# A change to a kernel

A Trainium2 kernel in raw Bass. Each change is traced through the code before it is run; then its result is given, and at the end why.

## The inputs

From the reference program:

~~~python
kernel_name = 'mk_cond_resid_d1_seqx_r4_ac04f9'
~~~

The reference program's inputs, by name, type and shape:

~~~text
x: float32 [32, 64, 1024]
cond_512: float32 [32, 128]
L0_cond_weights: float32 [4, 64, 64, 3]
L0_cond_biases: float32 [4, 64]
L0_cond_mod_w: float32 [4, 64, 128]
L0_cond_mod_b: float32 [4, 64]
~~~

## The kernel

This version passes the check below.

~~~python
from contextlib import ExitStack
import concourse.bass as bass
from concourse import mybir
F32 = mybir.dt.float32
F32R = mybir.dt.float32r
ACT = mybir.ActivationFunctionType
ALU = mybir.AluOpType
AX_X = mybir.AxisListType.X
P = 128
PASSES = ((0, 0), (0, 1), (1, 0))
BLUR = (1, 3, 3, 1)
BLURS = (1, 6, 15, 20, 15, 6, 1)
V_S0, V_A0, V_B0, V_E1, V_E2, V_D3, V_C, V_SB1, V_SB2, NVEC = range(10)
def modulated_conv_kernel(nc, x, cond, weights, biases, mod_w, mod_b, out):
    B, C, L = x.shape
    LAYERS, _, _, K = weights.shape
    STYLE = cond.shape[1]
    PAIRS = B // 2
    HALF = L // 2
    SCALE2 = 1.0 / (C * K * K)
    SCALE = float(SCALE2 ** 0.5)
    EPS = 1e-8
    BP = B + 2
    XW = L + 12
    NXS = HALF + 6
    NJ = (HALF + 4) // 2
    NM = HALF - 2
    NR, NA, NF, NH = 3, 2, 5, 7
    EDGE = 3
    ctx = ExitStack()
    with ctx:
        def sb(name, shape, dt=F32):
            return ctx.enter_context(nc.sbuf_tensor(name, shape, dt))
        def ps(name, shape):
            return ctx.enter_context(nc.psum_tensor(name, shape, F32))
        def sem(name):
            return ctx.enter_context(nc.semaphore(name))
        def per_slot(make, name, *a):
            return [make(f"{name}{s}", *a) for s in range(2)]
        ident = sb("ident", [P, P])
        wn = sb("wn", [C, LAYERS, C, K])
        mwn = sb("mwn", [P, 2, STYLE])
        cn = sb("cn", [B, STYLE])
        bn = sb("bn", [LAYERS, 2, C])
        biases2 = sb("biases2", [P, 2, LAYERS])
        mbias, bias = biases2[:, 0], biases2[:, 1]
        mwT = sb("mwT", [P, LAYERS, 2, C])
        cT = sb("cT", [P, B])
        style = sb("style", [P, LAYERS, B])
        style2 = sb("style2", [P, LAYERS, B])
        wsq = sb("wsq", [C, LAYERS, C, K])
        wsum = sb("wsum", [C, LAYERS, C])
        wsumT = sb("wsumT", [C, LAYERS, 2, C])
        dt_ = sb("dt_", [P, LAYERS, B])
        dq = sb("dq", [P, LAYERS, B])
        dr = sb("dr", [P, LAYERS, B])
        da = sb("da", [P, LAYERS, B])
        dm = sb("dm", [P, LAYERS, B])
        vec = sb("vec", [P, NVEC, BP])
        coef = sb("coef", [C, len(BLURS) + len(BLUR), 1])
        prod = sb("prod", [C, K, len(BLURS), C])
        blur1 = sb("blur1", [C, 2 * NF, C])
        blur = sb("blur", [C, 2, 6, C])
        F_st = sb("F_st", [P, NF, C])
        V_st = sb("V_st", [P, 2, P])
        V_hl = sb("V_hl", [P, 2, 2, P], F32R)
        G_mv = sb("G_mv", [P, NA, C])
        w0T = sb("w0T", [P, K, C])
        w0_st = sb("w0_st", [P, 2, P])
        sqrt_warm = sb("sqrt_warm", [P, 1])
        w0_hl = sb("w0_hl", [P, 2, 2, P], F32R)
        y_st = sb("y_st", [C, 6, C])
        z_st = sb("z_st", [P, 3, P])
        o_st = sb("o_st", [P, 3, C])
        xe = sb("xe", [C, 2, B, 8])
        xse = sb("xse", [C, 2, B, 8])
        x0e = sb("x0e", [C, 2, B, 7])
        ye = sb("ye", [P, 2, B, 6])
        ze = sb("ze", [P, 2, B, 5])
        yc = sb("yc", [P, B])
        zc = sb("zc", [P, B])
        oe = sb("oe", [C, B, 2, EDGE])
        xin = [per_slot(sb, f"xin{par}_", [P, XW]) for par in range(2)]
        xs = per_slot(sb, "xs", [P, 2, NXS], F32R)
        xr = [per_slot(sb, f"xr{par}_", [C, L]) for par in range(2)]
        x0f = per_slot(sb, "x0f", [P, 2, NJ])
        x0 = per_slot(sb, "x0", [P, 2, 2 * NJ], F32R)
        A_sb = sb("A_sb", [P, 2, NA, 2, C], F32R)
        R_sb = per_slot(sb, "R_sb", [P, NR, C])
        H_hl = sb("H_hl", [P, 2, NH, C], F32R)
        H_st = per_slot(sb, "H_st", [P, 2, NH + 1, C], F32R)
        ot = per_slot(sb, "ot", [C, L])
        p_l0 = per_slot(ps, "p_l0", [P, 2, 512])
        p_out = per_slot(ps, "p_out", [P, 512])
        p_R = ps("p_R", [P, 512])
        p_H = ps("p_H", [P, 512])
        padded = sem("padded")
        zeroed = sem("zeroed")
        ident_made = sem("ident_made")
        w_loaded = sem("w_loaded")
        mw_loaded = sem("mw_loaded")
        cond_loaded = sem("cond_loaded")
        b_loaded = sem("b_loaded")
        e_loaded = sem("e_loaded")
        x_loaded = [per_slot(sem, f"x_loaded{par}_") for par in range(2)]
        put = {n: sem(f"put_{n}") for n in ("styleT", "w0T", "w2T", "wsumT", "style", "demod", "GT", "FT", "oT",
                                            "x0e", "ye", "ze", "oe", "zc", "oc")}
        coef_made = sem("coef_made")
        blur_step = sem("blur_step")
        blurred = {n: sem(f"blurred_{n}") for n in ("1_twice", "3", "1")}
        copied = {n: sem(f"copied_{n}") for n in ("styleT", "w0_st", "w0T", "wsumT", "V_st", "w0h", "G_mv", "F_st", "Vh", "w2T", "o_st")}
        made = {n: sem(f"made_{n}") for n in ("wsum", "style2", "dt", "s0", "vec", "V", "w0l", "y_st",
                                              "zc", "xse", "x0e", "ye", "ze", "yc", "c", "oe")}
        dve_step = sem("dve_step")
        act_step = sem("act_step")
        sqrt_done = sem("sqrt_done")
        xh_made = per_slot(sem, "xh_made")
        xl_made = per_slot(sem, "xl_made")
        xr_made = per_slot(sem, "xr_made")
        l0_done = per_slot(sem, "l0_done")
        x0_evac = per_slot(sem, "x0_evac")
        x0h_made = per_slot(sem, "x0h_made")
        x0l_made = per_slot(sem, "x0l_made")
        Ah_made = per_slot(sem, "Ah_made")
        Al_made = per_slot(sem, "Al_made")
        R_done = sem("R_done")
        R_evac = per_slot(sem, "R_evac")
        H_done = sem("H_done")
        Hh_made = sem("Hh_made")
        Hl_made = sem("Hl_made")
        H_placed = per_slot(sem, "H_placed")
        main_done = per_slot(sem, "main_done")
        out_made = per_slot(sem, "out_made")
        edge_put = per_slot(sem, "edge_put")
        stored = per_slot(sem, "stored")
        def wait(eng, s, value):
            if not isinstance(value, int) or value > 0:
                eng.wait_ge(s, value)
        def col(v, n, lo=0, hi=P):
            return vec[lo:hi, v, bass.ds(n, 1)]
        block = ctx.enter_context(nc.Block())
        @block.gpsimd
        def _(pool):
            pool.memset(ident[:], 0.0).then_inc(zeroed, 1)
            pool.wait_ge(zeroed, 1)
            pool.affine_select(out=ident[:], in_=ident[:], compare_op=ALU.not_equal, fill=1.0, base=0,
                               pattern=[[-1, P]], channel_multiplier=1).then_inc(ident_made, 1)
            for j, v in enumerate(BLURS + BLUR):
                pool.memset(coef[:, j], float(v)).then_inc(coef_made, 1)
            for t in (blur1, blur, z_st, xe, x0e, ye, ze):
                pool.memset(t[:], 0.0).then_inc(zeroed, 1)
            count = 8
            for s in range(2):
                for rows, block in ((slice(0, C), NH), (slice(C, P), 0)):
                    pool.wait_ge(zeroed, count)
                    pool.memset(H_st[s][rows, :, block, :].bitcast(F32), 0.0).then_inc(zeroed, 1)
                    count += 1
            pool.wait_ge(zeroed, count)
            pool.wait_ge(w_loaded, 16)
            pool.wait_ge(coef_made, len(BLURS + BLUR))
            n_step = 0
            for dst, layer, j0, n, name in ((blur1[:], 1, 0, len(BLURS), "1_twice"),
                                            (blur[:, 1], 3, len(BLURS), len(BLUR), "3"),
                                            (blur[:, 0], 1, len(BLURS), len(BLUR), "1")):
                for k in range(K):
                    pool.tensor_tensor(prod[:, k, 0:n], wn[:, layer, :, k].unsqueeze(1).to_broadcast([C, n, C]),
                                       coef[:, j0:j0 + n].to_broadcast([C, n, C]), ALU.mult).then_inc(blur_step, 1)
                    n_step += 1
                for k in range(K):
                    pool.wait_ge(blur_step, n_step)
                    pool.tensor_tensor(dst[:, k:k + n], dst[:, k:k + n], prod[:, k, 0:n], ALU.add)\
                        .then_inc(blurred[name] if k == K - 1 else blur_step, 1)
                    n_step += k < K - 1
                pool.wait_ge(blurred[name], 1)
                if name == "1_twice":
                    pool.wait_ge(made["s0"], 1)
                    pool.wait_ge(e_loaded, 32)
                    for side in range(2):
                        pool.tensor_tensor(xse[:, side], xe[:, side],
                                           vec[0:C, V_S0, 0:B].unsqueeze(2).to_broadcast([C, B, 8]), ALU.mult)\
                            .then_inc(made["xse"], 1)
            pool.wait_ge(made["oe"], 1)
            def put_edges(p):
                for s in range(2):
                    wait(pool, stored[s], 16 * p)
                    n = p * 2 + s
                    pool.tensor_copy(ot[s][:, 0:EDGE], oe[:, bass.ds(n, 1), 0, :].rearrange("c a n -> c (a n)"))\
                        .then_inc(edge_put[s], 1)
                    pool.tensor_copy(ot[s][:, L - EDGE:L], oe[:, bass.ds(n, 1), 1, :].rearrange("c a n -> c (a n)"))\
                        .then_inc(edge_put[s], 1)
            put_edges(0)
            with pool.Fori(1, PAIRS) as p:
                put_edges(p)
        @block.sync
        def _(sp):
            sp.dma_start(mwn[:], mod_w.rearrange("(t l) c s -> (l c) t s", t=2)).then_inc(mw_loaded, 16)
            sp.dma_start(cn[:], cond).then_inc(cond_loaded, 16)
            sp.dma_start(wn[:], weights.rearrange("l o i k -> o l i k")).then_inc(w_loaded, 16)
            sp.dma_start(bn[:, 0, :], mod_b).then_inc(b_loaded, 16)
            sp.dma_start(bn[:, 1, :], biases).then_inc(b_loaded, 16)
            def load(s, p, par):
                n = p * 2 + s
                wait(sp, xl_made[s], p - 1)
                wait(sp, xr_made[s], p - 1)
                src = x[bass.ds(n, 1), :, :].rearrange("a c l -> (a c) l")
                sp.dma_start(xin[par][s][0:C, 2:2 + L], src).then_inc(x_loaded[par][s], 16)
                sp.dma_start(xin[par][s][C:P, 1:1 + L], src).then_inc(x_loaded[par][s], 16)
            def place_H(p):
                wait(sp, Hl_made, p + 1)
                wait(sp, main_done[1], p)
                sp.dma_start(H_st[1][0:C, :, 0:NH, :].bitcast(F32), H_hl[C:P].bitcast(F32)).then_inc(H_placed[1], 16)
                sp.dma_start(H_st[1][C:P, :, 1:NH + 1, :].bitcast(F32), H_hl[C:P].bitcast(F32)).then_inc(H_placed[1], 16)
            def store(s, p):
                n = p * 2 + s
                wait(sp, out_made[s], 2 * (p + 1))
                wait(sp, edge_put[s], 2 * (p + 1))
                dst = out[bass.ds(n, 1), :, :].rearrange("a c l -> (a c) l")
                sp.dma_start(dst, ot[s][:]).then_inc(stored[s], 16)
            sp.wait_ge(padded, 8)
            load(0, 0, 0)
            load(1, 0, 0)
            load(0, 1, 1)
            load(1, 1, 1)
            sp.wait_ge(zeroed, 5)
            sp.dma_start(xe[:, 0, :, 1:8], x[:, :, 0:7].rearrange("b c n -> c b n")).then_inc(e_loaded, 16)
            sp.dma_start(xe[:, 1, :, 0:7], x[:, :, L - 7:L].rearrange("b c n -> c b n")).then_inc(e_loaded, 16)
            place_H(0)
            def turn(p, par):
                load(0, p + 2, par)
                store(0, p)
                load(1, p + 2, par)
                place_H(p + 1)
                store(1, p)
            load(0, 2, 0)
            load(1, 2, 0)
            place_H(1)
            store(0, 0)
            store(1, 0)
            turn(1, 1)
            with sp.Fori(1, PAIRS // 2 - 1) as i:
                turn(i * 2, 0)
                turn(i * 2 + 1, 1)
            p = PAIRS - 2
            store(0, p)
            place_H(p + 1)
            store(1, p)
            for s in range(2):
                store(s, PAIRS - 1)
            for s in range(2):
                sp.wait_ge(stored[s], 16 * PAIRS)
        @block.tensor
        def _(pe):
            pe.wait_ge(ident_made, 1)
            pe.wait_ge(mw_loaded, 16)
            pe.wait_ge(cond_loaded, 16)
            for t in range(2):
                pe.transpose(p_l0[0][:, 0, t * P:(t + 1) * P], mwn[:, t, :], ident[:])
            pe.transpose(p_l0[0][:, 0, 2 * P:2 * P + B], cn[:], ident[0:B, 0:B]).then_inc(put["styleT"], 1)
            pe.wait_ge(w_loaded, 16)
            def taps_transposed(l, c0):
                for k in range(K):
                    for h in range(2):
                        ins = pe.matmul(p_out[0][h * C:(h + 1) * C, c0 + k * C:c0 + (k + 1) * C], wn[:, l, :, k],
                                        ident[0:C, 0:C], start=True, stop=True)
                return ins
            taps_transposed(0, 0).then_inc(put["w0T"], 1)
            pe.wait_ge(copied["styleT"], 1)
            for l in range(LAYERS):
                ins = pe.matmul(p_l0[0][:, 1, l * B:(l + 1) * B], mwT[:, l].rearrange("p a c -> p (a c)"), cT[:],
                                start=True, stop=True)
            pe.wait_ge(b_loaded, 32)
            for j in range(2):
                b0 = LAYERS * B + j * LAYERS
                for h in range(2):
                    ins = pe.matmul(p_l0[0][h * C:(h + 1) * C, 1, b0:b0 + LAYERS], bn[:, j, :],
                                    ident[0:LAYERS, 0:LAYERS], start=True, stop=True)
            ins.then_inc(put["style"], 1)
            pe.wait_ge(made["wsum"], 1)
            for l in range(LAYERS):
                ins = pe.transpose(p_l0[1][0:C, 0, l * C:(l + 1) * C], wsum[:, l, :], ident[0:C, 0:C])
            ins.then_inc(put["wsumT"], 1)
            pe.wait_ge(zeroed, 2)
            for h, block, k in ((0, 0, 2), (1, 0, None), (0, 1, 0), (1, 1, 1)):
                c0 = block * C
                ins = pe.matmul(p_out[1][h * C:(h + 1) * C, c0:c0 + C], wn[:, 3, :, 0 if k is None else k],
                                blur1[:, 2 * NF - 1] if k is None else ident[0:C, 0:C], start=True, stop=True)
            ins.then_inc(put["GT"], 1)
            pe.wait_ge(copied["wsumT"], 1)
            pe.wait_ge(made["style2"], 1)
            for l in range(LAYERS):
                ins = pe.matmul(p_l0[1][:, 1, l * B:(l + 1) * B], wsumT[:, l].rearrange("p a c -> p (a c)"),
                                style2[0:C, l, :], start=True, stop=True)
            ins.then_inc(put["demod"], 1)
            def compose_R(p):
                for s in range(2):
                    wait(pe, Al_made[s], p + 1)
                    wait(pe, R_evac[s], p)
                for q, (a, b) in enumerate(PASSES):
                    for st in range(2):
                        ins = pe.matmul(p_R[:, st * 2 * C:(st + NA) * 2 * C], V_hl[:, a, st, :],
                                        A_sb[:, b].rearrange("p a s c -> p (a s c)"),
                                        start=(q == 0 and st == 0), stop=(q == 2 and st == 1),
                                        skip_group_check=True)
                ins.then_inc(R_done, 1)
            def compose_H(p):
                wait(pe, Hl_made, p)
                wait(pe, R_evac[0], p + 1)
                wait(pe, R_evac[1], p + 1)
                for c in range(NF):
                    for s in range(2):
                        ins = pe.matmul(p_H[s * C:(s + 1) * C, c * C:(c + NR) * C], F_st[:, c, :],
                                        R_sb[s][:].rearrange("p a c -> p (a c)"), start=(c == 0), stop=(c == NF - 1),
                                        skip_group_check=True)
                ins.then_inc(H_done, 1)
            def layer0(s, p):
                wait(pe, xl_made[s], p + 1)
                wait(pe, x0_evac[s], p)
                for bank in range(2):
                    for q, (a, b) in enumerate(PASSES):
                        for st in range(2):
                            e0 = bank * NJ + st
                            ins = pe.matmul(p_l0[s][:, bank, 0:NJ], w0_hl[:, a, st, :], xs[s][:, b, e0:e0 + NJ],
                                            start=(q == 0 and st == 0), stop=(q == 2 and st == 1))
                ins.then_inc(l0_done[s], 1)
            def main(s, p):
                if s == 0:
                    wait(pe, H_placed[0], 2 * (p + 1))
                else:
                    wait(pe, H_placed[1], 32 * (p + 1))
                wait(pe, x0l_made[s], p + 1)
                wait(pe, out_made[s], 2 * p)
                for q, (a, b) in enumerate(PASSES):
                    for t in range(4):
                        blk = NH - 1 - 2 * t
                        ins = pe.matmul(p_out[s][:, 0:NM],
                                        H_st[s][:, a, blk:blk + 2, :].rearrange("p a c -> p (a c)"),
                                        x0[s][:, b, t:t + NM], start=(q == 0 and t == 0), stop=(q == 2 and t == 3))
                ins.then_inc(main_done[s], 1)
            pe.wait_ge(made["w0l"], 1)
            pe.wait_ge(made["style2"], 1)
            pe.wait_ge(copied["styleT"], 1)
            layer0(0, 0)
            pe.wait_ge(made["dt"], 1)
            layer0(1, 0)
            pe.wait_ge(blurred["1_twice"], 1)
            for m in range(NF):
                ins = pe.transpose(p_H[:, m * C:(m + 1) * C],
                                   blur1[:, 2 * m:2 * m + 2, :].rearrange("p t i -> p (t i)"), ident[0:C, 0:C])
            ins.then_inc(put["FT"], 1)
            pe.wait_ge(copied["w0T"], 1)
            taps_transposed(2, K * C).then_inc(put["w2T"], 1)
            pe.wait_ge(made["V"], 1)
            compose_R(0)
            pe.wait_ge(copied["w2T"], 1)
            pe.wait_ge(made["yc"], 1)
            for k in range(3):
                ins = pe.matmul(p_out[0][:, 0:B], z_st[:, k, :], yc[:], start=(k == 0), stop=(k == 2))
            ins.then_inc(put["zc"], 1)
            pe.wait_ge(copied["F_st"], 1)
            compose_H(0)
            pe.wait_ge(blurred["3"], 1)
            pe.wait_ge(copied["G_mv"], 1)
            for m in range(3):
                ins = pe.transpose(p_out[1][:, (NA + m) * C:(NA + m + 1) * C],
                                   blur[:, 1, 2 * m:2 * m + 2, :].rearrange("p t i -> p (t i)"), ident[0:C, 0:C])
            ins.then_inc(put["oT"], 1)
            compose_R(1)
            pe.wait_ge(made["zc"], 1)
            pe.wait_ge(copied["o_st"], 1)
            for k in range(3):
                ins = pe.matmul(p_out[1][0:C, 0:B], o_st[:, k, :], zc[:], start=(k == 0), stop=(k == 2))
            ins.then_inc(put["oc"], 1)
            layer0(0, 1)
            pe.wait_ge(zeroed, 12)
            p_e = p_l0[1][:, 0]
            def edge_x0():
                pe.wait_ge(made["xse"], 2)
                pe.wait_ge(x0_evac[1], 1)
                for k in range(K):
                    for side in range(2):
                        ins = pe.matmul(p_e[side * C:(side + 1) * C, 0:B * 6], w0T[0:C, k, :],
                                        xse[:, side, :, k:k + 6], start=(k == 0), stop=(k == K - 1),
                                        skip_group_check=True)
                ins.then_inc(put["x0e"], 1)
            def edge_y():
                pe.wait_ge(made["x0e"], 1)
                pe.wait_ge(made["y_st"], 1)
                for k in range(K):
                    c = 4 - 2 * k
                    ins = pe.matmul(p_e[:, 0:2 * B * 5], y_st[:, c:c + 2, :].rearrange("p a c -> p (a c)"),
                                    x0e[:, :, :, k:k + 5], start=(k == 0), stop=(k == K - 1))
                ins.then_inc(put["ye"], 1)
            def edge_z():
                pe.wait_ge(made["ye"], 1)
                pe.wait_ge(Hl_made, 2)
                for k in range(3):
                    ins = pe.matmul(p_H[:, 0:2 * B * 4], z_st[:, k, :], ye[:, :, :, k:k + 4],
                                    start=(k == 0), stop=(k == 2))
                ins.then_inc(put["ze"], 1)
            def edge_out():
                pe.wait_ge(made["ze"], 1)
                for k in range(3):
                    for side in range(2):
                        ins = pe.matmul(p_H[side * C:(side + 1) * C, 0:B * EDGE], o_st[:, k, :],
                                        ze[:, side, :, k:k + EDGE], start=(k == 0), stop=(k == 2),
                                        skip_group_check=True)
                ins.then_inc(put["oe"], 1)
            def turn(p):
                main(0, p)
                compose_R(p + 1)
                layer0(0, p + 1)
                compose_H(p + 1)
                main(1, p)
                layer0(1, p + 1)
            edge_x0()
            main(0, 0)
            edge_y()
            compose_H(1)
            pe.wait_ge(made["c"], 1)
            main(1, 0)
            edge_z()
            layer0(1, 1)
            edge_out()
            with pe.Fori(1, PAIRS - 1) as p:
                turn(p)
            main(0, PAIRS - 1)
            main(1, PAIRS - 1)
        @block.scalar
        def _(act):
            def copy(o, a, signal=act_step):
                act.activation(o, a, ACT.Copy).then_inc(signal, 1)
            act.wait_ge(padded, 1)
            act.activation(sqrt_warm[:], xin[0][0][:, 0:1], ACT.Sqrt)
            act.wait_ge(put["styleT"], 1)
            copy(cT[:], p_l0[0][:, 0, 2 * P:2 * P + B])
            for h in range(2):
                copy(mwT[:, :, h, :], p_l0[0][:, 0, 0:2 * P].rearrange("p (l c) -> p l c", c=C),
                     copied["styleT"] if h else act_step)
            act.wait_ge(padded, 9)
            act.wait_ge(put["w0T"], 1)
            wT = p_out[0][:, 0:3 * C].rearrange("p (k c) -> p k c", c=C)
            copy(w0_st[0:C, 0, 0:C], wT[0:C, 0])
            copy(w0_st[C:P, 0, 0:C], wT[C:P, 1])
            copy(w0_st[C:P, 0, C:P], wT[C:P, 0])
            copy(w0_st[0:C, 1, 0:C], wT[0:C, 2])
            copy(w0_st[0:C, 1, C:P], wT[0:C, 1])
            copy(w0_st[C:P, 1, C:P], wT[C:P, 2], copied["w0_st"])
            act.wait_ge(copied["w0_st"], 1)
            copy(w0_hl[:, 0], w0_st[:], copied["w0h"])
            copy(w0T[:], wT, copied["w0T"])
            act.wait_ge(put["wsumT"], 1)
            for h in range(2):
                copy(wsumT[:, :, h, :], p_l0[1][0:C, 0, 0:LAYERS * C].rearrange("p (l c) -> p l c", c=C),
                     copied["wsumT"] if h else act_step)
            def split_x(s, p, par, use):
                wait(act, x_loaded[par][s], 32 * (use + 1))
                wait(act, l0_done[s], p)
                act.activation(xs[s][:, 0, 0:NXS - 1], xin[par][s][:, 0:2 * NXS - 2:2], ACT.Copy,
                               scale=col(V_S0, p * 2 + s)).then_inc(xh_made[s], 1)
            def make_A(s, p):
                wait(act, R_done, p)
                act.activation(A_sb[:, 0, :, s], G_mv[:], ACT.Copy, scale=col(V_E2, p * 2 + s)).then_inc(Ah_made[s], 1)
            def evac_R(s, p):
                wait(act, R_done, p + 1)
                wait(act, H_done, p)
                act.activation(R_sb[s][:], p_R[:, 0:NR * 2 * C].rearrange("p (a s c) -> p a s c", s=2, c=C)[:, :, s],
                               ACT.Copy, scale=col(V_E1, p * 2 + s)).then_inc(R_evac[s], 1)
            def evac_x0(s, p):
                wait(act, l0_done[s], p + 1)
                wait(act, x0l_made[s], p)
                n = p * 2 + s
                act.activation(x0f[s][:], p_l0[s][:, :, 0:NJ], ACT.Identity, scale=col(V_A0, n),
                               bias=col(V_B0, n)).then_inc(x0_evac[s], 1)
            def evac_H(p):
                wait(act, H_done, p + 1)
                wait(act, H_placed[0], 2 * p)
                wait(act, H_placed[1], 32 * p)
                act.activation(H_hl[:, 0], p_H[:, 0:NH * C].rearrange("p (a c) -> p a c", c=C), ACT.Copy)\
                   .then_inc(Hh_made, 1)
            def residual(s, p, par):
                wait(act, out_made[s], 2 * (p - 1))
                act.activation(xr[par][s][:], xin[par][s][0:C, 2:2 + L], ACT.Identity, bias=col(V_C, p * 2 + s, 0, C))\
                   .then_inc(xr_made[s], 1)
            act.wait_ge(made["s0"], 1)
            split_x(0, 0, 0, 0)
            split_x(1, 0, 0, 0)
            act.wait_ge(put["GT"], 1)
            copy(G_mv[:], p_out[1][:, 0:NA * C].rearrange("p (a c) -> p a c", c=C), copied["G_mv"])
            act.wait_ge(w_loaded, 16)
            act.wait_ge(padded, 11)
            V = [wn[:, 2, :, K - 1 - b] for b in range(K)]
            copy(V_st[0:C, 0, 0:C], V[0])
            copy(V_st[C:P, 0, 0:C], V[1])
            copy(V_st[C:P, 0, C:P], V[0])
            copy(V_st[0:C, 1, 0:C], V[2])
            copy(V_st[0:C, 1, C:P], V[1])
            copy(V_st[C:P, 1, C:P], V[2], copied["V_st"])
            act.wait_ge(made["dt"], 1)
            act.activation(dq[:], dt_[:], ACT.Sqrt).then_inc(sqrt_done, 1)
            act.wait_ge(copied["V_st"], 1)
            copy(V_hl[:, 0], V_st[:], copied["Vh"])
            act.wait_ge(made["vec"], 1)
            act.wait_ge(copied["G_mv"], 1)
            make_A(0, 0)
            make_A(1, 0)
            evac_x0(0, 0)
            act.wait_ge(put["FT"], 1)
            act.activation(F_st[:], p_H[:, 0:NF * C].rearrange("p (a c) -> p a c", c=C), ACT.Copy,
                           scale=1.0 / 32).then_inc(copied["F_st"], 1)
            act.wait_ge(zeroed, 4)
            act.wait_ge(put["w2T"], 1)
            w2T = p_out[0][:, 3 * C:6 * C].rearrange("p (k c) -> p k c", c=C)
            copy(z_st[C:P, 0, 0:C], w2T[C:P, 0])
            copy(z_st[0:C, 1, 0:C], w2T[0:C, 1])
            copy(z_st[0:C, 1, C:P], w2T[0:C, 0])
            copy(z_st[C:P, 1, 0:C], w2T[C:P, 2])
            copy(z_st[C:P, 1, C:P], w2T[C:P, 1])
            copy(z_st[0:C, 2, C:P], w2T[0:C, 2], copied["w2T"])
            evac_R(0, 0)
            evac_R(1, 0)
            make_A(0, 1)
            make_A(1, 1)
            evac_x0(1, 0)
            split_x(0, 1, 1, 0)
            evac_H(0)
            act.wait_ge(put["oT"], 1)
            act.activation(o_st[:], p_out[1][:, NA * C:(NA + 3) * C].rearrange("p (a c) -> p a c", c=C), ACT.Copy,
                           scale=0.125).then_inc(copied["o_st"], 1)
            evac_R(0, 1)
            evac_R(1, 1)
            make_A(0, 2)
            make_A(1, 2)
            evac_x0(0, 1)
            split_x(1, 1, 1, 0)
            act.wait_ge(made["c"], 1)
            residual(0, 0, 0)
            residual(1, 0, 0)
            evac_H(1)
            residual(0, 1, 1)
            residual(1, 1, 1)
            evac_x0(1, 1)
            def turn(p, par, use):
                split_x(0, p + 1, 1 - par, use)
                evac_R(0, p + 1)
                evac_R(1, p + 1)
                make_A(0, p + 2)
                make_A(1, p + 2)
                evac_x0(0, p + 1)
                split_x(1, p + 1, 1 - par, use)
                residual(0, p + 1, 1 - par)
                evac_H(p + 1)
                residual(1, p + 1, 1 - par)
                evac_x0(1, p + 1)
            with act.Fori(0, PAIRS // 2 - 1) as i:
                turn(i * 2 + 1, 1, i + 1)
                turn(i * 2 + 2, 0, i + 1)
        @block.vector
        def _(dve):
            n_step = [0]
            def step(ins, name=None):
                if name:
                    ins.then_inc(made[name], 1)
                    last[0] = (made[name], 1)
                else:
                    n_step[0] += 1
                    ins.then_inc(dve_step, 1)
                    last[0] = (dve_step, n_step[0])
            last = [None]
            def then():
                dve.wait_ge(*last[0])
            def tt(o, a, b, op, name=None):
                step(dve.tensor_tensor(o, a, b, op), name)
            def ts(o, a, s1, s2=None, op0=ALU.mult, op1=ALU.bypass, name=None):
                if s2 is None:
                    step(dve.tensor_scalar(o, a, s1, None, op0), name)
                else:
                    step(dve.tensor_scalar(o, a, s1, s2, op0, op1), name)
            def stt(o, a, s1, b, op0, op1, name=None):
                step(dve.scalar_tensor_tensor(out=o, in0=a, scalar=s1, in1=b, op0=op0, op1=op1), name)
            for par in range(2):
                for s in range(2):
                    dve.memset(xin[par][s][:, 0:2], 0.0).then_inc(padded, 1)
                    dve.memset(xin[par][s][:, L:XW], 0.0).then_inc(padded, 1)
            for t in (w0_st, vec, V_st):
                dve.memset(t[:], 0.0).then_inc(padded, 1)
            dve.wait_ge(w_loaded, 16)
            tt(wsq[:], wn[:], wn[:], ALU.mult)
            then()
            step(dve.tensor_reduce(wsum[:], wsq[:], AX_X, ALU.add), "wsum")
            dve.wait_ge(put["style"], 1)
            dve.wait_ge(padded, 10)
            ts(biases2[:].rearrange("p j l -> p (j l)"), p_l0[0][:, 1, LAYERS * B:LAYERS * (B + 2)], 1.0)
            then()
            tt(style[:], p_l0[0][:, 1, 0:LAYERS * B].rearrange("p (l b) -> p l b", b=B),
               mbias.unsqueeze(2).to_broadcast([P, LAYERS, B]), ALU.add)
            then()
            ts(vec[:, V_S0, 0:B], style[:, 0, :], 1.0, name="s0")
            tt(style2[:], style[:], style[:], ALU.mult, "style2")
            def make_A(s, p):
                wait(dve, Ah_made[s], p + 1)
                dve.scalar_tensor_tensor(out=A_sb[:, 1, :, s], in0=G_mv[:], scalar=col(V_E2, p * 2 + s),
                                         in1=A_sb[:, 0, :, s].bitcast(F32), op0=ALU.mult, op1=ALU.subtract)\
                    .then_inc(Al_made[s], 1)
            def split_x(s, p, par):
                wait(dve, xh_made[s], p + 1)
                dve.scalar_tensor_tensor(out=xs[s][:, 1, 0:NXS - 1], in0=xin[par][s][:, 0:2 * NXS - 2:2],
                                         scalar=col(V_S0, p * 2 + s), in1=xs[s][:, 0, 0:NXS - 1].bitcast(F32),
                                         op0=ALU.mult, op1=ALU.subtract).then_inc(xl_made[s], 1)
            def split_x0(s, p):
                wait(dve, x0_evac[s], p + 1)
                wait(dve, main_done[s], p)
                src = x0f[s][:].rearrange("p a j -> p (a j)")
                dve.tensor_copy(x0[s][:, 0, :], src).then_inc(x0h_made[s], 1)
                dve.wait_ge(x0h_made[s], p + 1)
                dve.tensor_tensor(x0[s][:, 1, :], src, x0[s][:, 0, :].bitcast(F32), ALU.subtract)\
                    .then_inc(x0l_made[s], 1)
            def evac_H(p):
                wait(dve, Hh_made, p + 1)
                dve.tensor_tensor(H_hl[:, 1], p_H[:, 0:NH * C].rearrange("p (a c) -> p a c", c=C),
                                  H_hl[:, 0].bitcast(F32), ALU.subtract).then_inc(Hl_made, 1)
                dve.wait_ge(Hl_made, p + 1)
                wait(dve, main_done[0], p)
                for h in range(2):
                    dve.tensor_copy(H_st[0][h * C:(h + 1) * C, :, h:h + NH, :], H_hl[0:C].bitcast(F32))\
                       .then_inc(H_placed[0], 1)
            def finish(s, p, par):
                wait(dve, main_done[s], p + 1)
                wait(dve, xr_made[s], p + 1)
                wait(dve, stored[s], 16 * p)
                n = p * 2 + s
                k = NM - 1
                for h, (m0, c0) in enumerate(((1, EDGE + 1), (0, EDGE))):
                    cols = slice(c0, c0 + 2 * k - 1, 2)
                    dve.scalar_tensor_tensor(out=ot[s][:, cols], in0=p_out[s][h * C:(h + 1) * C, m0:m0 + k],
                                             scalar=col(V_D3, n, h * C, (h + 1) * C), in1=xr[par][s][:, cols],
                                             op0=ALU.mult, op1=ALU.add).then_inc(out_made[s], 1)
            dve.wait_ge(copied["w0h"], 1)
            tt(w0_hl[:, 1], w0_st[:], w0_hl[:, 0].bitcast(F32), ALU.subtract, "w0l")
            split_x(0, 0, 0)
            dve.wait_ge(put["demod"], 1)
            ts(dt_[:], p_l0[1][:, 1, 0:LAYERS * B].rearrange("p (l b) -> p l b", b=B), SCALE2, EPS,
               ALU.mult, ALU.add, "dt")
            split_x(1, 0, 0)
            dve.wait_ge(sqrt_done, 1)
            step(dve.reciprocal(dr[:], dq[:]))
            then()
            tt(da[:], dr[:], dr[:], ALU.mult)
            then()
            tt(da[:], da[:], dt_[:], ALU.mult)
            then()
            ts(da[:], da[:], -0.5 * SCALE, 1.5 * SCALE, ALU.mult, ALU.add)
            then()
            tt(dm[:], dr[:], da[:], ALU.mult)
            then()
            tt(vec[:, V_E2, 0:B], style[:, 3, :], dm[:, 2, :], ALU.mult)
            tt(vec[:, V_E1, 0:B], style[:, 2, :], style[:, 1, :], ALU.mult)
            tt(vec[:, V_A0, 0:B], dm[:, 1, :], dm[:, 0, :], ALU.mult)
            ts(vec[:, V_B0, 0:B], dm[:, 1, :], bias[:, 0:1], name="vec")
            dve.wait_ge(copied["Vh"], 1)
            tt(V_hl[:, 1], V_st[:], V_hl[:, 0].bitcast(F32), ALU.subtract, "V")
            make_A(0, 0)
            make_A(1, 0)
            ts(vec[:, V_D3, 0:B], dm[:, 3, :], 1.0)
            ts(vec[:, V_SB1, 0:B], style[:, 2, :], bias[:, 1:2])
            ts(vec[:, V_SB2, 0:B], style[:, 3, :], bias[:, 2:3])
            then()
            ts(yc[:], vec[:, V_SB1, 0:B], 2.0, name="yc")
            split_x0(0, 0)
            make_A(0, 1)
            make_A(1, 1)
            split_x0(1, 0)
            def bc(v, rows, width):
                return vec[rows, v, 0:B].unsqueeze(2).to_broadcast([rows.stop - rows.start, B, width])
            lo, all_ = slice(0, C), slice(0, P)
            split_x(0, 1, 1)
            dve.wait_ge(put["zc"], 1)
            tt(zc[:], p_out[0][:, 0:B], vec[:, V_E2, 0:B], ALU.mult)
            then()
            tt(zc[:], zc[:], vec[:, V_SB2, 0:B], ALU.add, "zc")
            evac_H(0)
            dve.wait_ge(put["oc"], 1)
            tt(vec[0:C, V_C, 0:B], p_out[1][0:C, 0:B], vec[0:C, V_D3, 0:B], ALU.mult)
            then()
            ts(vec[0:C, V_C, 0:B], vec[0:C, V_C, 0:B], bias[0:C, 3:4], op0=ALU.add, name="c")
            dve.wait_ge(blurred["1"], 1)
            ts(y_st[:], blur[:, 0], 0.25, name="y_st")
            dve.wait_ge(zeroed, 8)
            def edge(dst, src, rows, width, scale, offset, name, times=1.0):
                d = [dst[:, side, :, 1 - side:1 - side + width] for side in range(2)]
                for side in range(2):
                    tt(d[side], src(side, width), bc(scale, rows, width), ALU.mult)
                then()
                for side in range(2):
                    stt(d[side], bc(offset, rows, width), times, d[side], ALU.mult, ALU.add,
                        name if side and name else None)
            def one_after_the_other(bank):
                return lambda side, width: bank[:, side * B * width:(side + 1) * B * width]\
                    .rearrange("p (b n) -> p b n", n=width)
            def one_below_the_other(bank):
                return lambda side, width: bank[side * C:(side + 1) * C, 0:B * width]\
                    .rearrange("p (b n) -> p b n", n=width)
            p_e = p_l0[1][:, 0]
            def edge_x0():
                dve.wait_ge(put["x0e"], 1)
                edge(x0e, one_below_the_other(p_e), lo, 6, V_A0, V_B0, "x0e")
            def edge_y():
                dve.wait_ge(put["ye"], 1)
                edge(ye, one_after_the_other(p_e), all_, 5, V_E1, V_SB1, None, 2.0)
                then()
                stt(ye[0:C, 0, :, 1], vec[0:C, V_SB1, 0:B], -0.25, ye[0:C, 0, :, 1], ALU.mult, ALU.add)
                stt(ye[C:P, 1, :, 4], vec[C:P, V_SB1, 0:B], -0.25, ye[C:P, 1, :, 4], ALU.mult, ALU.add, "ye")
            def edge_z():
                dve.wait_ge(put["ze"], 1)
                edge(ze, one_after_the_other(p_H), all_, 4, V_E2, V_SB2, "ze")
            def edge_out():
                dve.wait_ge(put["oe"], 1)
                for op in range(3):
                    for side in range(2):
                        d = oe[:, :, side, :]
                        if op == 0:
                            tt(d, one_below_the_other(p_H)(side, EDGE), bc(V_D3, lo, EDGE), ALU.mult)
                        elif op == 1:
                            ts(d, d, bias[0:C, 3:4], op0=ALU.add)
                        else:
                            first = 4 if side else 1
                            tt(d, d, xe[:, side, :, first:first + EDGE], ALU.add, "oe" if side else None)
                    if op < 2:
                        then()
            def turn(p, par):
                split_x(0, p + 1, 1 - par)
                finish(0, p, par)
                make_A(0, p + 2)
                make_A(1, p + 2)
                split_x(1, p + 1, 1 - par)
                split_x0(0, p + 1)
                evac_H(p + 1)
                finish(1, p, par)
                split_x0(1, p + 1)
            edge_x0()
            make_A(0, 2)
            make_A(1, 2)
            split_x(1, 1, 1)
            finish(0, 0, 0)
            edge_y()
            evac_H(1)
            split_x0(0, 1)
            finish(1, 0, 0)
            edge_z()
            edge_out()
            split_x0(1, 1)
            with dve.Fori(0, PAIRS // 2 - 1) as i:
                turn(i * 2 + 1, 1)
                turn(i * 2 + 2, 0)
            finish(0, PAIRS - 1, 1)
            finish(1, PAIRS - 1, 1)
_INS = ["x", "cond_512", "L0_cond_weights", "L0_cond_biases", "L0_cond_mod_w", "L0_cond_mod_b"]
def kernel(**inputs):
    import numpy as _np
    import concourse.bacc as _bacc
    from concourse import mybir as _mybir
    from concourse.bass_utils import run_bass_kernel_spmd as _run
    nc = _bacc.Bacc("TRN2", target_bir_lowering=False, num_devices=1)
    arrays, args = {}, []
    for name in _INS:
        a = _np.ascontiguousarray(inputs[name])
        arrays[f"in_{name}_dram"] = a
        args.append(nc.dram_tensor(f"in_{name}_dram", a.shape, _mybir.dt.from_np(a.dtype), kind="ExternalInput").ap())
    shape = inputs["x"].shape
    args.append(nc.dram_tensor("out_0_dram", shape, _mybir.dt.float32, kind="ExternalOutput").ap())
    modulated_conv_kernel(nc, *args)
    r = _run(nc, [arrays], core_ids=[0])
    return r.results[0]["out_0_dram"]
~~~

## The check

Each version is built for the chip and then run in the instruction-level simulator with its race detector on. The run must end, and the outputs must be finite and agree with the reference within bounds. A version can fail by a data race, a semaphore race, a deadlock, NaN or inf, wrong values, a read of memory that it has not written, or a refusal by the build. The simulator fills memory that was never written with NaN and refuses most reads of bytes that still belong to an earlier tile.

## Change 1, to the kernel above

~~~diff
--- before.py
+++ after.py
@@ -103,7 +103,7 @@
         b_loaded = sem("b_loaded")
         e_loaded = sem("e_loaded")
         x_loaded = [per_slot(sem, f"x_loaded{par}_") for par in range(2)]
-        put = {n: sem(f"put_{n}") for n in ("styleT", "w0T", "w2T", "wsumT", "style", "demod", "GT", "FT", "oT",
+        put = {n: sem(f"put_{n}") for n in ("styleT", "w0T", "w2T", "wsumT", "mbias", "bias", "style", "demod", "GT", "FT", "oT",
                                             "x0e", "ye", "ze", "oe", "zc", "oc")}
         coef_made = sem("coef_made")
         blur_step = sem("blur_step")
@@ -193,11 +193,10 @@
                 put_edges(p)
         @block.sync
         def _(sp):
+            sp.dma_start(wn[:], weights.rearrange("l o i k -> o l i k")).then_inc(w_loaded, 16)
             sp.dma_start(mwn[:], mod_w.rearrange("(t l) c s -> (l c) t s", t=2)).then_inc(mw_loaded, 16)
             sp.dma_start(cn[:], cond).then_inc(cond_loaded, 16)
-            sp.dma_start(wn[:], weights.rearrange("l o i k -> o l i k")).then_inc(w_loaded, 16)
             sp.dma_start(bn[:, 0, :], mod_b).then_inc(b_loaded, 16)
-            sp.dma_start(bn[:, 1, :], biases).then_inc(b_loaded, 16)
             def load(s, p, par):
                 n = p * 2 + s
                 wait(sp, xl_made[s], p - 1)
@@ -218,6 +217,7 @@
                 sp.dma_start(dst, ot[s][:]).then_inc(stored[s], 16)
             sp.wait_ge(padded, 8)
             load(0, 0, 0)
+            sp.dma_start(bn[:, 1, :], biases).then_inc(b_loaded, 16)
             load(1, 0, 0)
             load(0, 1, 1)
             load(1, 1, 1)
@@ -250,35 +250,36 @@
                 sp.wait_ge(stored[s], 16 * PAIRS)
         @block.tensor
         def _(pe):
-            pe.wait_ge(ident_made, 1)
-            pe.wait_ge(mw_loaded, 16)
-            pe.wait_ge(cond_loaded, 16)
-            for t in range(2):
-                pe.transpose(p_l0[0][:, 0, t * P:(t + 1) * P], mwn[:, t, :], ident[:])
-            pe.transpose(p_l0[0][:, 0, 2 * P:2 * P + B], cn[:], ident[0:B, 0:B]).then_inc(put["styleT"], 1)
-            pe.wait_ge(w_loaded, 16)
             def taps_transposed(l, c0):
                 for k in range(K):
                     for h in range(2):
                         ins = pe.matmul(p_out[0][h * C:(h + 1) * C, c0 + k * C:c0 + (k + 1) * C], wn[:, l, :, k],
                                         ident[0:C, 0:C], start=True, stop=True)
                 return ins
+            def biases_down(j, bank):
+                for h in range(2):
+                    ins = pe.matmul(bank[h * C:(h + 1) * C, 0:LAYERS], bn[:, j, :], ident[0:LAYERS, 0:LAYERS],
+                                    start=True, stop=True)
+                return ins
+            pe.wait_ge(ident_made, 1)
+            pe.wait_ge(w_loaded, 16)
             taps_transposed(0, 0).then_inc(put["w0T"], 1)
+            pe.wait_ge(mw_loaded, 16)
+            pe.wait_ge(cond_loaded, 16)
+            for t in range(2):
+                pe.transpose(p_l0[0][:, 0, t * P:(t + 1) * P], mwn[:, t, :], ident[:])
+            pe.transpose(p_l0[0][:, 0, 2 * P:2 * P + B], cn[:], ident[0:B, 0:B]).then_inc(put["styleT"], 1)
+            pe.wait_ge(made["wsum"], 1)
+            for l in range(LAYERS):
+                ins = pe.transpose(p_l0[1][0:C, 0, l * C:(l + 1) * C], wsum[:, l, :], ident[0:C, 0:C])
+            ins.then_inc(put["wsumT"], 1)
+            pe.wait_ge(b_loaded, 16)
+            biases_down(0, p_R).then_inc(put["mbias"], 1)
             pe.wait_ge(copied["styleT"], 1)
             for l in range(LAYERS):
                 ins = pe.matmul(p_l0[0][:, 1, l * B:(l + 1) * B], mwT[:, l].rearrange("p a c -> p (a c)"), cT[:],
                                 start=True, stop=True)
-            pe.wait_ge(b_loaded, 32)
-            for j in range(2):
-                b0 = LAYERS * B + j * LAYERS
-                for h in range(2):
-                    ins = pe.matmul(p_l0[0][h * C:(h + 1) * C, 1, b0:b0 + LAYERS], bn[:, j, :],
-                                    ident[0:LAYERS, 0:LAYERS], start=True, stop=True)
             ins.then_inc(put["style"], 1)
-            pe.wait_ge(made["wsum"], 1)
-            for l in range(LAYERS):
-                ins = pe.transpose(p_l0[1][0:C, 0, l * C:(l + 1) * C], wsum[:, l, :], ident[0:C, 0:C])
-            ins.then_inc(put["wsumT"], 1)
             pe.wait_ge(zeroed, 2)
             for h, block, k in ((0, 0, 2), (1, 0, None), (0, 1, 0), (1, 1, 1)):
                 c0 = block * C
@@ -291,6 +292,8 @@
                 ins = pe.matmul(p_l0[1][:, 1, l * B:(l + 1) * B], wsumT[:, l].rearrange("p a c -> p (a c)"),
                                 style2[0:C, l, :], start=True, stop=True)
             ins.then_inc(put["demod"], 1)
+            pe.wait_ge(b_loaded, 32)
+            biases_down(1, p_H).then_inc(put["bias"], 1)
             def compose_R(p):
                 for s in range(2):
                     wait(pe, Al_made[s], p + 1)
@@ -342,6 +345,7 @@
             layer0(0, 0)
             pe.wait_ge(made["dt"], 1)
             layer0(1, 0)
+            pe.wait_ge(made["vec"], 1)
             pe.wait_ge(blurred["1_twice"], 1)
             for m in range(NF):
                 ins = pe.transpose(p_H[:, m * C:(m + 1) * C],
@@ -436,6 +440,10 @@
             for h in range(2):
                 copy(mwT[:, :, h, :], p_l0[0][:, 0, 0:2 * P].rearrange("p (l c) -> p l c", c=C),
                      copied["styleT"] if h else act_step)
+            act.wait_ge(put["wsumT"], 1)
+            for h in range(2):
+                copy(wsumT[:, :, h, :], p_l0[1][0:C, 0, 0:LAYERS * C].rearrange("p (l c) -> p l c", c=C),
+                     copied["wsumT"] if h else act_step)
             act.wait_ge(padded, 9)
             act.wait_ge(put["w0T"], 1)
             wT = p_out[0][:, 0:3 * C].rearrange("p (k c) -> p k c", c=C)
@@ -448,10 +456,6 @@
             act.wait_ge(copied["w0_st"], 1)
             copy(w0_hl[:, 0], w0_st[:], copied["w0h"])
             copy(w0T[:], wT, copied["w0T"])
-            act.wait_ge(put["wsumT"], 1)
-            for h in range(2):
-                copy(wsumT[:, :, h, :], p_l0[1][0:C, 0, 0:LAYERS * C].rearrange("p (l c) -> p l c", c=C),
-                     copied["wsumT"] if h else act_step)
             def split_x(s, p, par, use):
                 wait(act, x_loaded[par][s], 32 * (use + 1))
                 wait(act, l0_done[s], p)
@@ -587,10 +591,11 @@
             tt(wsq[:], wn[:], wn[:], ALU.mult)
             then()
             step(dve.tensor_reduce(wsum[:], wsq[:], AX_X, ALU.add), "wsum")
+            dve.wait_ge(put["mbias"], 1)
+            ts(mbias, p_R[:, 0:LAYERS], 1.0)
+            then()
             dve.wait_ge(put["style"], 1)
             dve.wait_ge(padded, 10)
-            ts(biases2[:].rearrange("p j l -> p (j l)"), p_l0[0][:, 1, LAYERS * B:LAYERS * (B + 2)], 1.0)
-            then()
             tt(style[:], p_l0[0][:, 1, 0:LAYERS * B].rearrange("p (l b) -> p l b", b=B),
                mbias.unsqueeze(2).to_broadcast([P, LAYERS, B]), ALU.add)
             then()
@@ -640,6 +645,8 @@
             dve.wait_ge(put["demod"], 1)
             ts(dt_[:], p_l0[1][:, 1, 0:LAYERS * B].rearrange("p (l b) -> p l b", b=B), SCALE2, EPS,
                ALU.mult, ALU.add, "dt")
+            dve.wait_ge(put["bias"], 1)
+            ts(bias, p_H[:, 0:LAYERS], 1.0)
             split_x(1, 0, 0)
             dve.wait_ge(sqrt_done, 1)
             step(dve.reciprocal(dr[:], dq[:]))
@@ -666,6 +673,10 @@
             then()
             ts(yc[:], vec[:, V_SB1, 0:B], 2.0, name="yc")
             split_x0(0, 0)
+            dve.wait_ge(put["zc"], 1)
+            tt(zc[:], p_out[0][:, 0:B], vec[:, V_E2, 0:B], ALU.mult)
+            then()
+            tt(zc[:], zc[:], vec[:, V_SB2, 0:B], ALU.add, "zc")
             make_A(0, 1)
             make_A(1, 1)
             split_x0(1, 0)
@@ -673,10 +684,6 @@
                 return vec[rows, v, 0:B].unsqueeze(2).to_broadcast([rows.stop - rows.start, B, width])
             lo, all_ = slice(0, C), slice(0, P)
             split_x(0, 1, 1)
-            dve.wait_ge(put["zc"], 1)
-            tt(zc[:], p_out[0][:, 0:B], vec[:, V_E2, 0:B], ALU.mult)
-            then()
-            tt(zc[:], zc[:], vec[:, V_SB2, 0:B], ALU.add, "zc")
             evac_H(0)
             dve.wait_ge(put["oc"], 1)
             tt(vec[0:C, V_C, 0:B], p_out[1][0:C, 0:B], vec[0:C, V_D3, 0:B], ALU.mult)
@@ -742,8 +749,8 @@
             split_x(1, 1, 1)
             finish(0, 0, 0)
             edge_y()
+            split_x0(0, 1)
             evac_H(1)
-            split_x0(0, 1)
             finish(1, 0, 0)
             edge_z()
             edge_out()
~~~

### Trace

1. Hunks in order.
 - Semaphores `put["mbias"]` and `put["bias"]` are added.
 - On sync, the `wn` load moves first. `bn[:, 1, :]` moves behind `padded` and `load(0, 0, 0)` and still increments `b_loaded`.
 - On tensor, the w0 taps move first, and `wsumT` moves before the style product. The bias transposes go to `p_R` (after `b_loaded` 16) and `p_H` (after `b_loaded` 32).
 - On tensor, a `made["vec"]` wait goes in front of the FT transposes.
 - On scalar, the `wsumT` copies precede the `w0_st` copies.
 - On vector, one write of `biases2` becomes two, `mbias` from `p_R` and `bias` from `p_H`.
 - On vector, `zc` moves before `make_A(0, 1)`, and `split_x0(0, 1)` moves before `evac_H(1)`.

2. Sync queue. `wn` has `w_loaded` to itself, `mwn` has `mw_loaded` and `cn` has `cond_loaded`, so reordering these three changes no count. Every reader of `wn` still waits `w_loaded` 16 or follows an instruction that does: the vector `wsq`, the scalar V copies, the pool products and the tensor taps.

3. New tensor start. `ident_made` 1 and `w_loaded` 16 precede `taps_transposed(0, 0)`, which writes `p_out[0]` columns 0 to 3C. `mw_loaded` and `cond_loaded` still precede the transposes into `p_l0[0]` bank 0. All operands have been written by then.

4. Do scalar and tensor wait in a cycle at the start? Tensor issues w0T, styleT, then waits `made["wsum"]`, which vector gives after `w_loaded` without waiting on tensor. Scalar waits `put["styleT"]`, copies, waits `put["wsumT"]`, copies, then `put["w0T"]`, already given. Tensor's wait for `copied["styleT"]` comes after `put["wsumT"]` and is met by the copies before it. This order is acyclic.

5. `p_R` as a bias bank. `biases_down(0, p_R)` writes columns 0:LAYERS on both partition halves, each with `start=True`; the halves are different quadrants. Vector waits `put["mbias"]`, reads the bank, then runs `then()`. The next write is `compose_R(0)`, behind `made["V"]`, which vector gives much later, after further completion waits. The bank has one user at a time.

6. `p_H` as a bias bank. `biases_down(1, p_H)` runs after `b_loaded` 32; vector waits `put["bias"]` and reads `p_H[:, 0:LAYERS]`. The FT transposes would overwrite it, and the new `pe.wait_ge(made["vec"], 1)` holds them. `made["vec"]` comes after `reciprocal` and several `then()` waits on higher `dve_step` values, so the bias read has finished. `bias[:, 0:1]` is first used in the "vec" instruction, after those same waits.

7. Does the `vec` wait deadlock? Vector needs `sqrt_done`; scalar's Sqrt needs `put["GT"]` (issued before demod), `padded` 11 and `made["dt"]`. `layer0(1, 0)` needs `split_x(1, 0, 0)`, which comes after the bias read and `put["bias"]`, issued before layer0. Nothing before `made["vec"]` needs FT. It closes.

8. `b_loaded`. The writers are `sp.dma_start(bn[:, 0, :], mod_b).then_inc(b_loaded, 16)` and, later on the same queue, `sp.dma_start(bn[:, 1, :], biases).then_inc(b_loaded, 16)`. The old code waited only for 32, the full total, before reading either half. Now tensor has `pe.wait_ge(b_loaded, 16)` before reading `bn[:, 0, :]`. Is the biases transfer held back until the first has landed, or until tensor passed that wait? Between the two issues stand `sp.wait_ge(padded, 8)`, which counts vector memsets, and `load(0, 0, 0)`, whose waits have value -1 and are skipped by `value > 0`. Neither depends on `b_loaded` nor on `put["mbias"]`.

9. So both transfers can be in flight on one semaphore. The Trainium skill's DMA page says completion is not FIFO per issuing engine, that each participating engine adds its own +1, and that two in-flight DMAs sharing one semaphore let a wait for the first's total pass early. It also says HWDGE adds 16 − k at once for a DMA on k engines. The slowest dimension of these transfers is LAYERS, at least 4 by the code, so with a small k the count can jump early. For example, if k = 4 for both, the two prefills give 24 before any data arrives, and 16 is already met. The wait at 16 can thus be met by increments of either DMA.

10. Could program position make it safe, since the second DMA is issued after other work? Queue position does not order the two increments, and `padded` 8 is reached by eight small memsets without regard to the mod_b transfer. Tensor may be late at the wait, behind `made["wsum"]`, but that comes from `w_loaded`, a different DMA. No line orders the first landing before the second increment. The reading of `bn[:, 0, :]` is therefore unordered with its write as well, as a consequence of the ambiguous wait.

11. Other counted waits, for comparison: `e_loaded` 32 and `H_placed[1]` 32 wait for both DMAs of a pair, and `x_loaded` 32 likewise. `padded` and `zeroed` partial counts come from a single compute engine's FIFO queue.

12. `zc` move. Vector waits `put["zc"]` after `split_x0(0, 0)`. Tensor gets there through `compose_R(0)` (Al_made 1 on both slots, given earlier), `copied["w2T"]` and `made["yc"]` (given earlier). Scalar reaches `copied["w2T"]` from `evac_x0(0, 0)`, FT and `put["w2T"]`, none needing `make_A(0, 1)` on vector. `V_SB2` was closed by the `then()` before `yc`. Acyclic.

13. `split_x0(0, 1)` needs `x0_evac[0]` 2 and `main_done[0]` 1. Scalar's `evac_x0(0, 1)` precedes its `evac_H(1)`, and tensor's `layer0(0, 1)` and `main(0, 0)` precede compose_H(1). Nothing waits on `evac_H(1)` here, so the swap holds.

14. Weighing. The new operands are legal PSUM reads by vector, the reused banks are ordered, and no wait cycle appears. The one fault is the wait at 16 on `b_loaded`, shared by two DMAs unordered with each other; it follows from the issue order alone. The forecast is that the race detector reports a semaphore race there, ahead of any wrong values.

Verdict before the run: it fails with a semaphore race (chance of passing: 12 in 100).

### Result

The version failed with a semaphore race.

~~~text
SemaphoreRace: PE (I-364) waits for semaphore $106 b_loaded >= 16, which can be met by SP (I-173) (incremented it to 16) and also by SP (I-177) (incremented it to 32): on hardware the wait may pass after either.
~~~

## Trying a fix

Steps 8 and 9 found this fault. In the message, PE (I-364) is the wait for `b_loaded` >= 16; SP (I-173) and SP (I-177) are the `mod_b` and `biases` loads, reaching 16 and 32. The repair must give each load its own semaphore.

~~~diff
--- before.py
+++ after.py
@@ -102,4 +102,5 @@
         cond_loaded = sem("cond_loaded")
         b_loaded = sem("b_loaded")
+        bias_loaded = sem("bias_loaded")
         e_loaded = sem("e_loaded")
         x_loaded = [per_slot(sem, f"x_loaded{par}_") for par in range(2)]
@@ -218,5 +219,5 @@
             sp.wait_ge(padded, 8)
             load(0, 0, 0)
-            sp.dma_start(bn[:, 1, :], biases).then_inc(b_loaded, 16)
+            sp.dma_start(bn[:, 1, :], biases).then_inc(bias_loaded, 16)
             load(1, 0, 0)
             load(0, 1, 1)
@@ -293,5 +294,5 @@
                                 style2[0:C, l, :], start=True, stop=True)
             ins.then_inc(put["demod"], 1)
-            pe.wait_ge(b_loaded, 32)
+            pe.wait_ge(bias_loaded, 16)
             biases_down(1, p_H).then_inc(put["bias"], 1)
             def compose_R(p):
~~~

Only the `mod_b` load now raises `b_loaded`, and only the `biases` load raises `bias_loaded`, so each wait for 16 counts one DMA's full total. Both halves of `bn` are ordered before their transposes, and the late load stays. One more semaphore is needed. The remaining risk is a fault hidden behind the first, in the reused `p_R` and `p_H` or the moved vector work; their waits hold on recounting. Chance of passing: 90 in 100.

The patched version passed the check.

The run bears out the cure, and by the code the patch adds no wait. The patched version was not run on a chip, and no hunk of the change was tested alone. In the try, "must give each load its own semaphore" is too strong: a sync wait for `b_loaded` 16 before the `biases` load would also order the increments.

## Why change 1 failed

A wait for a part of a count of DMA increments is safe only when each increment outside it is ordered after the wait or after the increments that it counts. Before the change, the one wait for 32 took the full total before either half of `bn` was read. On a chip, the Trainium skill's DMA page allows the early pass, so tensor could transpose `bn[:, 0, :]` before `mod_b` lands; how often is not known.

The trace in hindsight. The forecast was right, by the right cause. Steps 8 and 9 decided it, and the prefill example holds (12 + 12 = 24, already above 16).

Step 13 is false in "Nothing waits on `evac_H(1)` here": `edge_z` has `pe.wait_ge(Hl_made, 2)`, and `place_H(1)` waits for `Hl_made` 2. The swap still makes no cycle, because nothing that `split_x0(0, 1)` needs depends on `evac_H(1)`.

The run showed no second fault. The bank reuse, the `vec` wait and the `zc` move remain in the patched version.

To carry over. When a change splits a wait for a full total, or adds an increment to a semaphore that is waited on by count, check that each increment that a wait does not count is ordered after that wait or after the increments that it counts; otherwise add that order or give the uncounted increments a semaphore of their own.
